# A change to a kernel

A Trainium2 kernel in raw Bass for eight cores. Each change is traced through the code before it is run; then its result is given, and at the end why.

## The inputs

The reference program's inputs, by name, type and shape, before any split over the cores:

~~~text
L0_attn_x: float32 [16, 256, 128]
L0_attn_in_proj_w: float32 [512, 128]
L0_attn_conv_w: float32 [256, 1, 4]
L0_attn_conv_b: float32 [256]
L0_attn_x_proj_w: float32 [40, 256]
L0_attn_dt_proj_w: float32 [256, 8]
L0_attn_dt_proj_b: float32 [256]
L0_attn_A_log: float32 [256, 16]
L0_attn_D: float32 [256]
L0_attn_out_proj_w: float32 [128, 256]
L0_attn_ln1_g: float32 [128]
L0_attn_ln1_b: float32 [128]
L0_attn_ln2_g: float32 [128]
L0_attn_ln2_b: float32 [128]
L0_attn_ffn_w1: float32 [512, 128]
L0_attn_ffn_b1: float32 [512]
L0_attn_ffn_w2: float32 [128, 512]
L0_attn_ffn_b2: float32 [128]
L0_ffn_Wg: float32 [8, 128, 512]
L0_ffn_Wu: float32 [8, 128, 512]
L0_ffn_Wd: float32 [8, 512, 128]
~~~

## The kernel

This version passes the check below. Parts that the changes do not touch are left out, as marked.

~~~python
from contextlib import ExitStack
import concourse.bass as bass
from concourse import mybir
F32 = mybir.dt.float32
F32R = mybir.dt.float32r
ALU = mybir.AluOpType
ACT = mybir.ActivationFunctionType
CORES = 8
P = 128
EPS = 1e-5
DMA = 16
TAPS = 4
NS = 16
# ... lines 14 to 32 left out
ACT_AT = {"split_hi 5": 2.5, "split_hi 6": 3, "split_down 0": 8.36, "split_down 1": 9, "split_hi 7": 9.39,
# ... lines 34 to 36 left out
POOL_AT = {"rsqrt 1 0": -0.89, "rsqrt 2 0": 4.11, "first 0": 5.5, "second 0": 7.25, "first 1": 9.11,
           "second 1": 11, "first 2": 14.5, "second 2": 15.74, "split_lo 5": 15.74, "first 3": 15.74,
           "split_lo 6": 15.74, "split_lo 7": 15.74, "split_down 0": 15.741, "residuals": 15.742,
           "rsqrt 1 1": 15.743, "split_down 1": 15.75, "split_down 2": 15.753, "split_down 3": 15.9,
           "split_down 4": 15.91, "rsqrt 2 1": 15.99, "split_down 5": 15.99, "split_down 6": 15.99,
           "split_down 7": 15.99}
def placed(table, start, end):
# ... lines 44 to 50 stand in the diff
    DI = win.shape[1] // 2
    NT = DI // P
    WIDE = NT * L
    FT = FF // P
    PAIRS = NE * FT // 2
# ... lines 56 to 61 stand in the diff
    NR = NS // 4
    TOTAL = NCH * NS
    SPLITS = range(PAIRS - 2, NCH * PAIRS - 2)
    assert DM == P and NT == 2 and NCH == 2 and NJ == 2 and WIDE == 512
    with ExitStack() as ctx:
        def sb(name, shape, dt=F32):
            return ctx.enter_context(nc.sbuf_tensor(name, shape, dt))
        def bank(name):
            return ctx.enter_context(nc.psum_tensor(name, [P, 512], F32))
        def sem(name):
            return ctx.enter_context(nc.semaphore(name))
        par = sb("par", [P, PACKED])
        a_neg = sb("a_neg", [P, NT, NS])
# ... lines 75 to 83 stand in the diff
        b2_rows = sb("b2_rows", [P, DM])
        w_stage = sb("w_stage", [P, STAGE_RING, 2, FF])
        w_hi = sb("w_hi", [P, NE, 2, FF], F32R)
        w_lo = sb("w_lo", [P, NE, 2, FF], F32R)
        w_down = sb("w_down", [P, NE, FF])
        ident = sb("ident", [P, P])
        ident_r = sb("ident_r", [P, P], F32R)
        diag_d = sb("diag_d", [P, NT, P])
        idle = sb("idle", [P, 256], mybir.dt.bfloat16)
        pick = sb("pick", [XP, BC])
        pick_r = sb("pick_r", [XP, BC], F32R)
        minus_half = sb("minus_half", [P, NJ])
        xf = sb("xf", [P, NCH, NJ, DM])
        xb = sb("xb", [P, NCH, NJ, DM])
        xn = sb("xn", [P, NCH, NJ, DM])
        xnT = sb("xnT", [P, NCH, TAPS - 1 + L])
        xc = sb("xc", [P, NCH, WIDE])
        sz = sb("sz", [P, NCH, WIDE])
# ... lines 102 to 108 stand in the diff
            dA = scans_only.enter_context(nc.sbuf_tensor("dA", [P, DA_RING, NT, L], F32))
            w = scans_only.enter_context(nc.sbuf_tensor("w", [P, W_RING, WIDE], F32))
        wd_hi = sb("wd_hi", [P, NE, FF], F32R)
        wd_lo = sb("wd_lo", [P, NE, FF], F32R)
        hm_hi = sb("hm_hi", [P, 2, 2 * L], F32R)
        hm_lo = sb("hm_lo", [P, 2, 2 * L], F32R)
# ... lines 115 to 121 stand in the diff
        hT = sb("hT", [P, L])
        fh = wconv
        x_hi = sb("x_hi", [P, NCH, L], F32R)
        x_lo = sb("x_lo", [P, NCH, L], F32R)
# ... lines 126 to 129 left out
        stats = sb("stats", [P, 4, NCH, NJ, 6])
        mv = sb("mv", [P, 4, NCH, NJ, 2])
        ve = sb("ve", [P, 4, NCH, NJ])
        rstd = sb("rstd", [P, 4, NCH, NJ])
        ps_g = [bank("ps_g0"), bank("ps_g1")]
        ps_u = [bank("ps_u0"), bank("ps_u1")]
        ps_m = bank("ps_m")
        ps_b = bank("ps_b")
        ps_c = bank("ps_c")
# ... lines 139 to 146 stand in the diff
        bc_stored, stored = sem("bc_stored"), sem("stored")
        b_loaded = [sem(f"b_loaded{r}") for r in range(B_RING)]
# ... lines 149 to 155 stand in the diff
        ln_var = [sem(f"ln_var{k}") for k in range(4)]
        ln_rstd = [sem(f"ln_rstd{k}") for k in range(4)]
        ln_done = [sem(f"ln_done{k}") for k in range(4)]
        turned = [sem(f"turned{k}") for k in range(4)]
        xnT_ready, conv_done, z_done, xc_ready, sz_ready = (
            sem("xnT_ready"), sem("conv_done"), sem("z_done"), sem("xc_ready"), sem("sz_ready"))
        xproj_done, bc_hi, bc_ready, dt_done = sem("xproj_done"), sem("bc_hi"), sem("bc_ready"), sem("dt_done")
        dt_ready, u_ready = sem("dt_ready"), sem("u_ready")
        b_spread, b_copied, bc_rows, c_spread = sem("b_spread"), sem("b_copied"), sem("bc_rows"), sem("c_spread")
        w_first, dA_ready, w_ready, scanned, read_out, y_summed, dx_added, first_added, second_added, quad_added = (
            sem("w_first"), sem("dA_ready"), sem("w_ready"), sem("scanned"), sem("read_out"), sem("y_summed"), sem("dx_added"),
            sem("first_added"), [sem("second_added_pool"), sem("second_added_dve")], sem("quad_added"))
        y2_ready, out_done, x1_ready, xs_ready, hT_ready, xs1_ready = (
            sem("y2_ready"), sem("out_done"), sem("x1_ready"), sem("xs_ready"), sem("hT_ready"), sem("xs1_ready"))
        ffn1_done, fh_ready, ffn2_done, x2_ready = sem("ffn1_done"), sem("fh_ready"), sem("ffn2_done"), sem("x2_ready")
        x_hi_ready, x_lo_ready = sem("x_hi_ready"), sem("x_lo_ready")
        gates_full, ups_full, silu_ready, hm_ready, hm_hi_ready, hm_lo_ready, down_done = (
            sem("gates_full"), sem("ups_full"), sem("silu_ready"), sem("hm_ready"), sem("hm_hi_ready"),
            sem("hm_lo_ready"), sem("down_done"))
        yT_ready, res_ready = sem("yT_ready"), sem("res_ready")
        def col(name, k=0):
            return par[:, PACK[name][0] + k:PACK[name][0] + k + 1]
        def tile(t):
            return slice(t * L, (t + 1) * L)
        def blk(j):
            return slice(j * P, (j + 1) * P)
        def split_turn(e):
            return (e - SPLITS.start // 2) % NE
        def slot(c, n):
            return hc[:, (n + c * (n // 4)) % HC_RING, :]
        def since(eng, s, value):
            if value > 0:
                eng.wait_ge(s, value)
        def twice(a):
            return a.unsqueeze(1).to_broadcast([P, NT, L])
        def both(a):
            return a.rearrange("p (t l) -> p t l", t=NT)
        block = ctx.enter_context(nc.Block())
        @block.sync
        def _(sp):
            def load_expert(e):
                since(sp, w_hi_made, e - STAGE_RING + 1)
                since(sp, w_lo_made, e - STAGE_RING + 1)
                slot = w_stage[:, e % STAGE_RING, :, :]
                done = stage_loaded[e % STAGE_RING]
                sp.dma_start(slot[:, 0, :], wg[e, :, :]).then_inc(done, DMA)
                sp.dma_start(slot[:, 1, :], wu[e, :, :]).then_inc(done, DMA)
            def load_down(e):
                sp.dma_start(w_down[:, e, :].rearrange("p (k d) -> p k d", d=DM),
                             wd[e, :, :].rearrange("(k p) d -> p k d", p=P)).then_inc(wd_loaded[e], DMA)
            def store_bc(c):
                sp.wait_ge(bc_rows, c + 1)
                sp.dma_start(bc_dram[c, :, :], bc_raw[:, :]).then_inc(bc_stored, DMA)
                sp.wait_ge(bc_stored, DMA * (c + 1))
            def load_b(c, q):
                g = c * NQ + q
                since(sp, w_ready, 2 * (g - B_RING) + 1)
                sp.dma_start(b_rep[:, g % B_RING, :].rearrange("p (i l) -> p i l", i=2),
                             bc_dram[c, 2 * q:2 * q + 2, :].unsqueeze(0).to_broadcast([P, 2, L])
                             ).then_inc(b_loaded[g % B_RING], DMA)
            def load_c(q):
                since(sp, read_out, NS + 2 * (q - C_RING + 1) if q >= C_RING else 0)
                sp.dma_start(c_rep[:, q % C_RING, :].rearrange("p (i l) -> p i l", i=2),
                             bc_dram[1, NS + 2 * q:NS + 2 * q + 2, :].unsqueeze(0).to_broadcast([P, 2, L])
                             ).then_inc(c_loaded[q % C_RING], DMA)
# ... lines 221 to 244 stand in the diff
            for q in range(NQ):
                load_b(1, q)
                load_c(q)
                if q == NQ - 3:
                    load_expert(6)
                    load_expert(7)
            for c in range(NCH):
                store(c)
            sp.wait_ge(stored, DMA * NCH)
        @block.tensor
        def _(pe):
            mm = nc.tensor.matmul
            def turn(k, c, dst, src):
                for j in range(NJ):
                    last = nc.tensor.transpose(dst[:, blk(j)], src[:, blk(j)], ident[:, :])
                last.then_inc(turned[k], 1)
            def wake(times, dst):
                pe.wait_ge(zeroed, 1)
                for _ in range(times):
                    mm(dst[:, 0:256], idle[:, 0:P], idle[:, :], start=True, stop=True)
            def turn1(c):
                pe.wait_ge(ln_done[0], c + 1)
                pe.wait_ge(ident_made, 1)
                turn(0, c, ps_g[c], xn[:, c, :, :].rearrange("p j d -> p (j d)"))
            def conv(c, t):
                if t == 0:
                    pe.wait_ge(xnT_ready, c + 1)
                since(pe, xc_ready, NT * (c - 1) + t + 1)
                for k in range(TAPS):
                    pe.wait_ge(wconv_made, k + 1)
                    last = mm(ps_u[t][:, 0:L], wconv[:, k, blk(t)], xnT[:, c, k:k + L],
                              start=(k == 0), stop=(k == TAPS - 1))
# ... lines 277 to 283 stand in the diff
                last.then_inc(z_done, 1)
# ... lines 285 to 302 stand in the diff
                              start=True, stop=True)
                last.then_inc(s, 1)
            def spread_b():
                pe.wait_ge(bc_ready, 1)
                spread(ps_b, 0, 0, b_spread)
# ... lines 308 to 314 stand in the diff
                if q == 0:
                    pe.wait_ge(dt_ready, NT)
                    pe.wait_ge(diag_made, NT)
                    for t in range(NT):
                        mm(ps_y[:, tile(t)], diag_d[:, t, :], xc[:, 0, tile(t)], start=(t == 0), stop=False)
                for n in (2 * q, 2 * q + 1):
                    pe.wait_ge(read_out, n + 1)
                    mm(ps_y[:, :], ident[:, :], slot(0, n), start=False, stop=n == NS - 1).then_inc(y_summed, 1)
            def sum_quad(r):
# ... lines 324 to 326 left out
                mm(ps_y[:, :], ident[:, :], slot(1, 4 * r), start=(r == 0), stop=(r == NR - 1)).then_inc(y_summed, 1)
            def add_in(a, dst):
                for j in range(NJ):
                    mm(dst[:, blk(j)], ident[:, :], a[:, j, :], start=(j == 0), stop=False)
            def out_proj(c, dst):
# ... lines 332 to 334 left out
                pe.wait_ge(tailw_loaded, 3 * DMA)
                for j in range(NJ):
                    for t in range(NT):
                        last = mm(dst[:, blk(j)], y2[:, t * L + j * P:t * L + (j + 1) * P], wout_sb[:, t, :],
                                  start=(c == 1 and j == 0 and t == 0), stop=(j == NJ - 1 and t == NT - 1))
                last.then_inc(out_done, 1)
            def turn23(k, c, dst):
                pe.wait_ge(ln_done[k], c + 1)
                turn(k, c, dst, xn[:, c, :, :].rearrange("p j d -> p (j d)"))
            def ffn1(c, f, dst):
                if f == 0:
                    pe.wait_ge(hT_ready, c + 1)
                mm(dst[:, 0:L], w1_sb[:, blk(f)], hT[:, :], start=True, stop=True).then_inc(ffn1_done, 1)
            def ffn2(c, f, dst):
                pe.wait_ge(fh_ready, FFT * c + f + 1)
                for j in range(NJ):
                    last = mm(dst[:, blk(j)], fh[:, f, blk(j)], w2_sb[:, f, :], start=(c == 1 and f == 0 and j == 0),
                              stop=(f == FFT - 1 and j == NJ - 1))
                if f == FFT - 1:
                    last.then_inc(ffn2_done, 1)
            def up(c, p):
                g, (e, half) = c * PAIRS + p, divmod(p, 2)
                pe.wait_ge(w_lo_made, e + 1)
                pe.wait_ge(w_hi_made, e + 1)
                if p == 0:
                    pe.wait_ge(x_hi_ready, c + 1)
                since(pe, hm_ready, g - 1)
                for part, dst, s in ((0, ps_g[p % 2], gates_full), (1, ps_u[p % 2], ups_full)):
                    for i in range(2):
                        f = blk(2 * half + i)
                        mm(dst[:, tile(i)], w_lo[:, e, part, f], x_hi[:, c, :], start=True, stop=False)
                        mm(dst[:, tile(i)], w_hi[:, e, part, f], x_hi[:, c, :], start=False, stop=False)
                        if p == 0 and part == 0 and i == 0:
                            pe.wait_ge(x_lo_ready, c + 1)
                        last = mm(dst[:, tile(i)], w_hi[:, e, part, f], x_lo[:, c, :], start=False, stop=True)
                    last.then_inc(s, 1)
            def down(c, p):
                g, (e, half) = c * PAIRS + p, divmod(p, 2)
                acc = ps_m[:, 0:L]
                if p == 0:
                    if c == 0:
                        pe.wait_ge(bc_ready, NCH)
# ... lines 377 to 387 left out
                for i in range(2):
                    f, t, stop = blk(2 * half + i), tile(i), g in (PAIRS - 1, SPLITS.stop - 1) and i == 1
                    if split:
                        mm(acc, wd_hi[:, e, f], hm_hi[:, p % 2, t], start=False, stop=False)
                        mm(acc, wd_hi[:, e, f], hm_lo[:, p % 2, t], start=False, stop=False)
                        last = mm(acc, wd_lo[:, e, f], hm_hi[:, p % 2, t], start=False, stop=stop)
                    else:
                        last = mm(acc, w_down[:, e, f], hm[:, p % 2, t], start=False, stop=stop)
                last.then_inc(down_done, 1)
            def down_turned(p, dst):
# ... lines 398 to 400 left out
                e, half = divmod(p, 2)
                pe.wait_ge(wd_loaded[e], DMA)
                for i in range(2):
                    for j in range(NJ):
                        last = mm(dst[:, blk(j)], hm[:, p % 2, i * L + j * P:i * L + (j + 1) * P],
                                  w_down[:, e, blk(2 * half + i)], start=(p == PAIRS - 2 and i == 0 and j == 0),
                                  stop=(p == PAIRS - 1 and i == 1 and j == NJ - 1))
                last.then_inc(down_done, 1)
            def add_turned(dst):
                pe.wait_ge(yT_ready, NCH)
                for j in range(NJ):
                    mm(dst[:, blk(j)], yT[:, blk(j)], ident[:, :], start=False, stop=False)
            def turn4(c, dst):
                pe.wait_ge(yT_ready, c + 1)
                turn(3, c, dst, yT)
# ... lines 416 to 428 stand in the diff
            z(0)
            z(1)
            spread_c(1)
            for q in range(NQ):
                sum_y(q)
                if q + 2 < NQ:
                    spread_c(q + 2)
# ... lines 436 to 442 stand in the diff
            pe.wait_ge(dt_ready, NT * NCH)
            turn23(1, 0, ps_u[0])
            pe.wait_ge(xs_ready, 1)
            add_in(xs[:, 0, :].rearrange("p (j d) -> p j d", d=DM), ps_g[0])
            wake(3, ps_m)
            for f, dst in enumerate((ps_g[1], ps_u[1], ps_m)):
                ffn1(0, f, dst)
# ... lines 450 to 453 left out
            wake(20, ps_m)
            turn23(2, 0, ps_g[1])
            wake(7, ps_m)
# ... lines 457 to 482 left out
        def _(act):
            fn = nc.scalar.activation
            def evac1(c):
                act.wait_ge(turned[0], c + 1)
                act.wait_ge(par_loaded, DMA)
                fn(xnT[:, c, TAPS - 1:], ps_g[c][:, 0:L], ACT.Identity, scale=col("g1"), bias=col("b1")).then_inc(xnT_ready, 1)
            def silu_x(c, t):
                act.wait_ge(conv_done, NT * c + t + 1)
                fn(xc[:, c, tile(t)], ps_u[t][:, 0:L], ACT.Silu, bias=col("conv_b", t)).then_inc(xc_ready, 1)
            def silu_z(c):
                act.wait_ge(z_done, c + 1)
                fn(sz[:, c, :], ps_g[c][:, :], ACT.Silu).then_inc(sz_ready, 1)
            def softplus(c):
                nc.scalar.preload_act_table_set("softplus")
                act.wait_ge(dt_done, c + 1)
                for t in range(NT):
                    fn(dt[:, c, tile(t)], ps_dt[c][:, tile(t)], ACT.Softplus, bias=col("dt_b", t)).then_inc(dt_ready, 1)
                nc.scalar.preload_act_table_set("exp_and_others")
            def exps(c, n):
                g = c * NS + n
# ... lines 503 to 521 stand in the diff
            def relu(c, f, src):
                act.wait_ge(ffn1_done, FFT * c + f + 1)
                since(act, ffn2_done, c)
                fn(fh[:, f, :], src[:, 0:L], ACT.Relu, bias=col("ffn_b1", f)).then_inc(fh_ready, 1)
            def split_x(c, src):
                act.wait_ge(turned[2], c + 1)
                fn(x_hi[:, c, :], src[:, 0:L], ACT.Copy).then_inc(x_hi_ready, 1)
            def split_hi(e):
                act.wait_ge(stage_loaded[e % STAGE_RING], 2 * DMA * (e // STAGE_RING + 1))
                fn(w_hi[:, e, :, :], w_stage[:, e % STAGE_RING, :, :], ACT.Copy).then_inc(w_hi_made, 1)
            def split_down(k):
                e = (SPLITS.start // 2 + k) % NE
                act.wait_ge(scanned, TOTAL)
                act.wait_ge(wd_loaded[e], DMA)
                fn(wd_hi[:, e, :], w_down[:, e, :], ACT.Copy).then_inc(wd_hi_made, 1)
            def silu(c, p):
                g = c * PAIRS + p
                act.wait_ge(gates_full, g + 1)
                since(act, hm_ready, g - 1)
                fn(sg[:, p % 2, :], ps_g[p % 2][:, :], ACT.Silu).then_inc(silu_ready, 1)
            def hm_high(g):
                act.wait_ge(hm_ready, g + 1)
                if g - 2 in SPLITS:
                    act.wait_ge(down_done, g - 1)
                    act.wait_ge(hm_lo_ready, g - 1 - SPLITS.start)
                fn(hm_hi[:, g % 2, :], hm[:, g % 2, :], ACT.Copy).then_inc(hm_hi_ready, 1)
            def take_sum(c):
# ... lines 549 to 570 stand in the diff
                        silu_x(1, t)
# ... lines 572 to 579 stand in the diff
            for n in range(NS):
                exps(1, n)
            nc.scalar.preload_act_table_set("silu_and_others")
            for g in range(NCH * PAIRS):
# ... lines 584 to 587 left out
                for name, numbers in placed(ACT_AT, g, g + 1):
                    if name == "split_hi":
                        split_hi(*numbers)
# ... lines 591 to 602 left out
        def _(dve):
            tt, ts, stt = nc.vector.tensor_tensor, nc.vector.tensor_scalar, nc.vector.scalar_tensor_tensor
            def ln_stats(k, c, src):
                for j in range(NJ):
                    last = nc.vector.bn_stats(stats[:, k, c, j, :], src[:, blk(j)])
                last.then_inc(ln_steps[k], 1)
                dve.wait_ge(ln_steps[k], 2 * c + 1)
                for j in range(NJ):
                    last = nc.vector.bn_aggr(mv[:, k, c, j, :], stats[:, k, c, j, :])
                last.then_inc(ln_steps[k], 1)
                dve.wait_ge(ln_steps[k], 2 * c + 2)
                ts(ve[:, k, c, :], mv[:, k, c, :, 1], EPS, None, ALU.add).then_inc(ln_var[k], 1)
            def ln_norm(k, c, dst, src):
                dve.wait_ge(ln_rstd[k], c + 1)
                for j in range(NJ):
                    last = ts(dst[:, j, :], src[:, blk(j)], mv[:, k, c, j, 0:1], rstd[:, k, c, j:j + 1],
                              ALU.subtract, ALU.mult)
                return last
# ... lines 621 to 625 left out
            def evac1(c):
                dve.wait_ge(turned[0], c + 1)
                dve.wait_ge(par_loaded, DMA)
                ts(xnT[:, c, TAPS - 1:], ps_g[c][:, 0:L], col("g1"), col("b1"), ALU.mult, ALU.add).then_inc(xnT_ready, 1)
            def norm1_end(c):
# ... lines 631 to 656 stand in the diff
                dve.wait_ge(dA_ready, g + 1)
                dve.wait_ge(*((w_ready, g) if g else (w_first, 1)))
                since(dve, read_out, g - H_RING + 1)
                nc.vector.tensor_tensor_scan(h[:, g % H_RING, :], dA[:, g % DA_RING, :, :].rearrange("p t l -> p (t l)"),
                                             w[:, g % W_RING, :], 0.0, ALU.mult, ALU.add).then_inc(scanned, 1)
            def read(c, n):
# ... lines 663 to 682 left out
                tt(both(slot(c, n)), both(h[:, g % H_RING, :]), twice(c_pair[:, tile(n % 2)]), ALU.mult).then_inc(read_out, 1)
# ... lines 684 to 689 left out
            def add_quad(r):
                dve.wait_ge(first_added, r + 1)
                if r == NR - 1:
                    dve.wait_ge(read_out, TOTAL)
                    tt(slot(1, 4 * r + 2), slot(1, 4 * r + 2), slot(1, 4 * r + 3), ALU.add).then_inc(second_added[1], 1)
# ... lines 695 to 697 left out
                tt(slot(1, 4 * r), slot(1, 4 * r), slot(1, 4 * r + 2), ALU.add).then_inc(quad_added, 1)
            def gate(c):
# ... lines 700 to 702 left out
                if c:
                    for t in range(NT):
                        stt(y2[:, tile(t)], xc[:, c, tile(t)], col("D", t), ps_y[:, tile(t)], ALU.mult, ALU.add).then_inc(dx_added, 1)
                    dve.wait_ge(dx_added, NT)
                tt(y2[:, :], y2[:, :] if c else ps_y[:, :], sz[:, c, :], ALU.mult).then_inc(y2_ready, 1)
            def norm2(c, src):
                dve.wait_ge(out_done, c + 1)
                if c:
                    tt(x1[:, :], flat(c), src[:, 0:L], ALU.add).then_inc(x1_ready, 1)
# ... lines 712 to 717 left out
            def residuals(src):
                dve.wait_ge(xb_ready, 1)
                tt(xs[:, 0, :], xb[:, 0, :, :].rearrange("p j d -> p (j d)"), src[:, 0:L], ALU.add).then_inc(xs_ready, 1)
            def norm3(c, src):
                dve.wait_ge(ffn2_done, c + 1)
                if c:
                    dve.wait_ge(xs1_ready, 1)
                    tt(x1[:, :], xs[:, c, :], src[:, 0:L], ALU.add).then_inc(x2_ready, 1)
# ... lines 726 to 731 left out
            def evac2(c, src):
                dve.wait_ge(turned[1], c + 1)
                ts(hT[:, :], src[:, 0:L], col("g2"), col("b2"), ALU.mult, ALU.add).then_inc(hT_ready, 1)
            def relu(c, f, src):
                dve.wait_ge(ffn1_done, FFT * c + f + 1)
                ts(fh[:, f, :], src[:, 0:L], col("ffn_b1", f), 0.0, ALU.add, ALU.max).then_inc(fh_ready, 1)
            def split_hi(e):
                dve.wait_ge(stage_loaded[e % STAGE_RING], 2 * DMA * (e // STAGE_RING + 1))
                nc.vector.tensor_copy(w_hi[:, e, :, :], w_stage[:, e % STAGE_RING, :, :]).then_inc(w_hi_made, 1)
            def high_x(c, src):
                dve.wait_ge(turned[2], c + 1)
                nc.vector.tensor_copy(x_hi[:, c, :], src[:, 0:L]).then_inc(x_hi_ready, 1)
            def split_x(c, src):
                dve.wait_ge(x_hi_ready, c + 1)
                tt(x_lo[:, c, :], src[:, 0:L], x_hi[:, c, :].bitcast(F32), ALU.subtract).then_inc(x_lo_ready, 1)
            def times(c, p):
# ... lines 748 to 752 left out
                else:
                    since(dve, down_done, g - 1)
                tt(hm[:, p % 2, :], sg[:, p % 2, :], ps_u[p % 2][:, :], ALU.mult).then_inc(hm_ready, 1)
            def hm_low(g):
# ... lines 757 to 759 left out
                tt(hm_lo[:, g % 2, :], hm[:, g % 2, :], hm_hi[:, g % 2, :].bitcast(F32), ALU.subtract).then_inc(hm_lo_ready, 1)
            def norm4(c, src):
                if c == 0:
                    dve.wait_ge(turned[3], 1)
                else:
                    dve.wait_ge(down_done, NCH * PAIRS)
                ln_stats(3, c, src[:, 0:L])
# ... lines 767 to 796 stand in the diff
                for name, numbers in placed(DVE_AT, start, end):
                    if name == "scan":
                        scan(1, *numbers)
                    if name == "read":
# ... lines 801 to 805 left out
                    if name == "norm2":
                        norm2(1, ps_b)
# ... lines 808 to 838 left out
            for g in range(NCH * PAIRS):
# ... lines 840 to 844 left out
            norm4(1, ps_b)
            norm4_end(1, ps_b)
        @block.gpsimd
        def _(pool):
            tt = nc.gpsimd.tensor_tensor
# ... lines 850 to 855 stand in the diff
                q = c * NQ + n // 2
                if q == 0:
                    pool.wait_ge(b_copied, 1)
                else:
                    pool.wait_ge(b_loaded[q % B_RING], DMA * (q // B_RING + (q % B_RING > 0)))
                since(pool, scanned, g - W_RING + 1)
                tt(both(w[:, g % W_RING, :]), both(u[:, c, :]), twice(b_rep[:, q % B_RING, tile(n % 2)]),
                   ALU.mult).then_inc(w_ready, 1)
            def add(r, first, s):
                n = 4 * r + first
                pool.wait_ge(read_out, NS + n + 2)
                tt(slot(1, n), slot(1, n), slot(1, n + 1), ALU.add).then_inc(s, 1)
            def add_bias():
                pool.wait_ge(b2_loaded, DMA)
                for c in range(NCH):
                    pool.wait_ge(x_loaded[c], DMA)
                    tt(xb[:, c, :, :], xf[:, c, :, :], b2_rows[:, :].unsqueeze(1).to_broadcast([P, NJ, DM]),
                       ALU.add).then_inc(xb_ready, 1)
            def residuals():
                pool.wait_ge(xb_ready, NCH)
                pool.wait_ge(x1_ready, 1)
                tt(xs[:, 1, :], x1[:, :], xb[:, 1, :, :].rearrange("p j d -> p (j d)"), ALU.add).then_inc(xs1_ready, 1)
            def split_lo(e):
                pool.wait_ge(w_hi_made, e + 1)
                tt(w_lo[:, e, :, :], w_stage[:, e % STAGE_RING, :, :], w_hi[:, e, :, :].bitcast(F32),
                   ALU.subtract).then_inc(w_lo_made, 1)
            def split_down(k):
                e = (SPLITS.start // 2 + k) % NE
                pool.wait_ge(wd_hi_made, k + 1)
                tt(wd_lo[:, e, :], w_down[:, e, :], wd_hi[:, e, :].bitcast(F32), ALU.subtract).then_inc(wd_lo_made, 1)
            nc.gpsimd.memset(minus_half[:, :], -0.5).then_inc(consts_made, 1)
            nc.gpsimd.memset(ident[:, :], 0.0).then_inc(pick_steps, 1)
# ... lines 888 to 890 left out
            nc.gpsimd.affine_select(out=ident[:, :], in_=ident[:, :], compare_op=ALU.not_equal, fill=1.0,
                                    base=0, pattern=[[-1, P]], channel_multiplier=1).then_inc(ident_made, 1)
            rsqrt(0, 0)
            for part in range(2):
                nc.gpsimd.affine_select(out=pick[:, :], in_=pick[:, :], compare_op=ALU.not_equal, fill=1.0,
                                        base=-part * LO, pattern=[[-1, BC]], channel_multiplier=1).then_inc(pick_steps, 1)
                pool.wait_ge(pick_steps, 3 + part)
            pool.wait_ge(ident_made, 1)
# ... lines 899 to 909 stand in the diff
                if n >= 0:
                    dbx(1, n)
                for name, numbers in placed(POOL_AT, n, n + 1):
# ... lines 913 to 918 left out
                    if name == "split_lo":
                        split_lo(*numbers)
# ... lines 921 to 926 left out
def kernel(L0_attn_x, L0_attn_in_proj_w, L0_attn_conv_w, L0_attn_conv_b, L0_attn_x_proj_w, L0_attn_dt_proj_w,
# ... lines 928 to 930 left out
    import numpy as np
    import concourse.bacc as bacc
    from concourse.bass_utils import run_bass_kernel_spmd
    def channels(a, tail=1):
        a = np.asarray(a).reshape(-1, P, tail)
        return a.transpose(1, 0, 2).reshape(P, -1)
    parts = {
        "g1": channels(L0_attn_ln1_g), "b1": channels(L0_attn_ln1_b),
        "g2": channels(L0_attn_ln2_g), "b2": channels(L0_attn_ln2_b),
        "conv_b": channels(L0_attn_conv_b), "dt_b": channels(L0_attn_dt_proj_b), "D": channels(L0_attn_D),
        "ffn_b1": channels(L0_attn_ffn_b1), "A_log": channels(L0_attn_A_log, NS),
    }
# ... lines 943 to 958 stand in the diff
        "ffn_b2": np.broadcast_to(np.asarray(L0_attn_ffn_b2), (P, P)),
        "wg": np.asarray(L0_ffn_Wg), "wu": np.asarray(L0_ffn_Wu), "wd": np.asarray(L0_ffn_Wd),
    }
    shared = {k: np.ascontiguousarray(v) for k, v in shared.items()}
    x = np.asarray(L0_attn_x)
    per = x.shape[0] // CORES
    in_maps = [{"x": np.ascontiguousarray(x[i * per:(i + 1) * per]), **shared} for i in range(CORES)]
    nc = bacc.Bacc("TRN2", target_bir_lowering=False, num_devices=1, dynamic_dma_scratch_size=1024)
    args = {k: nc.dram_tensor(k, v.shape, mybir.dt.from_np(v.dtype), kind="ExternalInput").ap()
            for k, v in in_maps[0].items()}
    out = nc.dram_tensor("out", in_maps[0]["x"].shape, F32, kind="ExternalOutput").ap()
    bc_dram = nc.dram_tensor("bc_dram", (per, 2 * NS, x.shape[1]), F32).ap()
    build(nc, **args, bc_dram=bc_dram, out=out)
    r = run_bass_kernel_spmd(nc, in_maps, core_ids=list(range(CORES)))
    return np.concatenate([r.results[i]["out"] for i in range(CORES)], axis=0)
~~~

## The check

Each version is built for the chip and then run in the instruction-level simulator with its race detector on. The run must end, and the outputs must be finite and agree with the reference within bounds. A version can fail by a data race, a semaphore race, a deadlock, NaN or inf, wrong values, a read of memory that it has not written, or a refusal by the build. The simulator fills memory that was never written with NaN and refuses most reads of bytes that still belong to an earlier tile. The race detector takes semaphore waits and drains, with what follows from them, as order. Queue order serves between TensorE's matmuls and transposes, except in the row-tile case below; on another engine it does not order a compute instruction's write after an earlier compute instruction's read, whatever the distance. It also counts as data races, when nothing orders them, two engines on one PSUM bank and 32-partition quadrant, reads included; two matmuls from different row tiles of one tiling mode into one bank and quadrant; and two Pool instructions in which different Q7 cores both read or both write the same 16 partitions, the cores being counted from each operand's start partition. A wait on an engine's compute instruction covers its earlier compute instructions. Most reads of SBUF or PSUM bytes last written under another tensor's name are refused, padding included.

## Change 1, to the kernel above

~~~diff
--- before.py
+++ after.py
@@ -44,7 +44,7 @@
     for key in sorted((k for k, at in table.items() if start <= at < end), key=table.get):
         name, *numbers = key.split()
         yield name, [int(n) for n in numbers]
-def build(nc, x, packed, conv_rows, win, xproj, dtproj, wout, w1, w2, ffn_b2, wg, wu, wd, bc_dram, out):
+def build(nc, x, packed, conv_rows, win, xproj, rank_w, wout, w1, w2, ffn_b2, wg, wu, wd, bc_dram, out):
     NCH, L, DM = x.shape
     NE, _, FF = wg.shape
     NJ = L // P
@@ -56,6 +56,7 @@
     FFT = w1.shape[1] // P
     BC = 2 * NS
     XP = xproj.shape[1]
+    RANK = rank_w.shape[0]
     LO = 64
     DA_RING, W_RING, H_RING, HC_RING, STAGE_RING, B_RING, C_RING = 14, 6, 3, 4, 3, 4, 4
     NQ = NS // 2
@@ -75,9 +76,9 @@
         win_sb = sb("win_sb", [P, 2 * DI])
         wconv = sb("wconv", [P, TAPS, DI])
         xproj_sb = sb("xproj_sb", [P, NT, XP])
-        dtw = sb("dtw", [XP, DI])
-        dtw_hi = sb("dtw_hi", [XP, DI], F32R)
-        dtw_lo = sb("dtw_lo", [XP, DI], F32R)
+        ones = sb("ones", [1, P])
+        wdt = sb("wdt", [P, NT, DI])
+        bc_raw = sb("bc_raw", [BC, L])
         wout_sb = sb("wout_sb", [P, NT, DM])
         w1_sb = sb("w1_sb", [P, FFT * P])
         w2_sb = sb("w2_sb", [P, FFT, DM])
@@ -102,7 +103,6 @@
         bc = sb("bc", [XP, NCH, L], F32R)
         dt = sb("dt", [P, NCH, WIDE])
         u = sb("u", [P, NCH, WIDE])
-        bc_raw = dtw[0:BC, :]
         b_rep = sb("b_rep", [P, B_RING, 2 * L])
         c_rep = sb("c_rep", [P, C_RING, 2 * L])
         with ExitStack() as scans_only:
@@ -115,7 +115,8 @@
         assert 2 * NE * FF + 4 * 2 * L == (DA_RING + W_RING) * WIDE
         h = sb("h", [P, H_RING, WIDE])
         hc = sb("hc", [P, HC_RING, WIDE])
-        conv_sb = hc[:, 0:2, :].rearrange("p a b -> p (a b)")
+        conv_row = hc[0:1, 0:2, :].rearrange("p a b -> p (a b)")
+        rank_sb = hc[0:RANK, 2, :]
         y2 = win_sb
         x1 = sb("x1", [P, L])
         xs = dt[:, :, 0:L]
@@ -139,8 +140,8 @@
         ps_y = bank("ps_y")
         ps_cs = [ps_c, ps_b]
         ps_dt = [ps_y, ps_u[0]]
-        par_loaded, conv_loaded, win_loaded = sem("par_loaded"), sem("conv_loaded"), sem("win_loaded")
-        xproj_loaded, dtw_loaded, tailw_loaded, b2_loaded, xb_ready = sem("xproj_loaded"), sem("dtw_loaded"), sem("tailw_loaded"), sem("b2_loaded"), sem("xb_ready")
+        par_loaded, conv_loaded, win_loaded, winz_loaded = sem("par_loaded"), sem("conv_loaded"), sem("win_loaded"), sem("winz_loaded")
+        xproj_loaded, rank_loaded, tailw_loaded, b2_loaded, xb_ready = sem("xproj_loaded"), sem("rank_loaded"), sem("tailw_loaded"), sem("b2_loaded"), sem("xb_ready")
         x_loaded = [sem(f"x_loaded{c}") for c in range(NCH)]
         stage_loaded = [sem(f"stage_loaded{r}") for r in range(STAGE_RING)]
         wd_loaded = [sem(f"wd_loaded{e}") for e in range(NE)]
@@ -149,7 +150,7 @@
         c_loaded = [sem(f"c_loaded{r}") for r in range(C_RING)]
         zeroed, ident_made, consts_made, pick_steps = sem("zeroed"), sem("ident_made"), sem("consts_made"), sem("pick_steps")
         a_exp, a_made, diag_made = sem("a_exp"), sem("a_made"), sem("diag_made")
-        wconv_made, dtw_split = sem("wconv_made"), sem("dtw_split")
+        taps_spread, wconv_made, wdt_done, wdt_ready = sem("taps_spread"), sem("wconv_made"), sem("wdt_done"), sem("wdt_ready")
         w_hi_made, w_lo_made = sem("w_hi_made"), sem("w_lo_made")
         wd_hi_made, wd_lo_made = sem("wd_hi_made"), sem("wd_lo_made")
         ln_steps = [sem(f"ln_steps{k}") for k in range(4)]
@@ -221,24 +222,25 @@
             def store(c):
                 sp.wait_ge(res_ready, c + 1)
                 sp.dma_start(out[c, :, :].rearrange("(j p) d -> p j d", p=P), res[:, c, :, :]).then_inc(stored, DMA)
-            for c in range(NCH):
+            def load_x(c):
                 sp.dma_start(xf[:, c, :, :], x[c, :, :].rearrange("(j p) d -> p j d", p=P)).then_inc(x_loaded[c], DMA)
-                if c == 0:
-                    sp.dma_start(win_sb[:, :], win).then_inc(win_loaded, DMA)
+            load_x(0)
+            sp.dma_start(win_sb[:, 0:DI], win[:, 0:DI]).then_inc(win_loaded, DMA)
+            load_x(1)
             sp.dma_start(xproj_sb[:, :, :], xproj.rearrange("(t p) n -> p t n", p=P)).then_inc(xproj_loaded, DMA)
-            sp.dma_start(dtw[:, :], dtproj).then_inc(dtw_loaded, DMA)
+            sp.dma_start(win_sb[:, DI:2 * DI], win[:, DI:2 * DI]).then_inc(winz_loaded, DMA)
             for e in range(STAGE_RING):
                 load_expert(e)
             store_bc(0)
             for q in range(1, B_RING):
                 load_b(0, q)
-            for e in range(STAGE_RING, 6):
-                load_expert(e)
             sp.dma_start(wout_sb[:, :, :], wout.rearrange("(t p) n -> p t n", p=P)).then_inc(tailw_loaded, DMA)
             sp.dma_start(w1_sb[:, :], w1).then_inc(tailw_loaded, DMA)
             sp.dma_start(w2_sb[:, :, :], w2.rearrange("(k p) n -> p k n", p=P)).then_inc(tailw_loaded, DMA)
             for q in range(B_RING, NQ):
                 load_b(0, q)
+            for e in range(STAGE_RING, 6):
+                load_expert(e)
             for e in range(NE):
                 load_down(e)
             store_bc(1)
@@ -277,7 +279,7 @@
                 last.then_inc(conv_done, 1)
             def z(c):
                 pe.wait_ge(xnT_ready, c + 1)
-                pe.wait_ge(win_loaded, DMA)
+                pe.wait_ge(winz_loaded, DMA)
                 for t in range(NT):
                     last = mm(ps_g[c][:, tile(t)], win_sb[:, DI + t * P:DI + (t + 1) * P],
                               xnT[:, c, TAPS - 1:], start=True, stop=True)
@@ -285,18 +287,30 @@
             def x_proj(c):
                 pe.wait_ge(xc_ready, NT * (c + 1))
                 pe.wait_ge(xproj_loaded, DMA)
-                since(pe, bc_ready, c)
+                pe.wait_ge(wdt_ready, 1)
+                since(pe, bc_rows, c)
                 for t in range(NT):
                     last = mm(ps_m[0:XP, 0:L], xproj_sb[:, t, :], xc[:, c, tile(t)], start=(t == 0), stop=(t == NT - 1))
                 last.then_inc(xproj_done, 1)
-            def dt_proj(c):
-                pe.wait_ge(bc_ready, c + 1)
-                pe.wait_ge(dtw_split, 2)
-                since(pe, xc_ready, NT * NCH * c)
+            def spread_taps():
+                pe.wait_ge(zeroed, 2)
+                pe.wait_ge(conv_loaded, DMA)
+                for i, dst in enumerate((ps_b, ps_c)):
+                    mm(dst[:, :], ones[:, :], conv_row[:, i * WIDE:(i + 1) * WIDE], start=True, stop=True).then_inc(taps_spread, 1)
+            def fold_dt():
+                pe.wait_ge(rank_loaded, DMA)
                 for t in range(NT):
-                    mm(ps_dt[c][:, tile(t)], dtw_hi[:, blk(t)], bc[:, c, :], start=True, stop=False)
-                    last = mm(ps_dt[c][:, tile(t)], dtw_lo[:, blk(t)], bc[:, c, :], start=False, stop=True)
-                last.then_inc(dt_done, 1)
+                    last = mm(ps_m[:, tile(t)], rank_sb[:, blk(t)], rank_sb[:, DI:2 * DI], start=True, stop=True)
+                last.then_inc(wdt_done, 1)
+            def dt_proj(c, k):
+                pe.wait_ge(xc_ready, NT * c + k + 1)
+                if k == 0:
+                    pe.wait_ge(wdt_ready, 1)
+                for t in range(NT):
+                    last = mm(ps_dt[c][:, tile(t)], wdt[:, k, blk(t)], xc[:, c, tile(k)], start=(k == 0 and t == 0),
+                              stop=(k == NT - 1 and t == NT - 1))
+                if k == NT - 1:
+                    last.then_inc(dt_done, 1)
             def spread(dst, c, n0, s):
                 for i in range(2):
                     last = mm(dst[:, tile(i)], pick_r[:, n0 + i:n0 + i + 1].to_broadcast([XP, P]), bc[:, c, :],
@@ -308,7 +322,7 @@
             def spread_c(q):
                 pe.wait_ge(bc_ready, 1)
                 if q == 1:
-                    pe.wait_ge(w_first, 1)
+                    pe.wait_ge(b_copied, 1)
                 since(pe, read_out, 2 * (q - 1))
                 spread(ps_cs[q % 2], 0, NS + 2 * q, c_spread)
             def sum_y(q):
@@ -416,13 +430,17 @@
             def front(c):
                 for t in range(NT):
                     conv(c, t)
-            wake(22, ps_b)
+            wake(12, ps_y)
+            spread_taps()
+            fold_dt()
+            wake(4, ps_y)
             turn1(0)
-            wake(6, ps_b)
+            wake(3, ps_y)
             front(0)
+            dt_proj(0, 0)
             turn1(1)
+            dt_proj(0, 1)
             x_proj(0)
-            dt_proj(0)
             spread_b()
             spread_c(0)
             front(1)
@@ -436,7 +454,8 @@
                 if q == 2:
                     x_proj(1)
                 if q == 3:
-                    dt_proj(1)
+                    for k in range(NT):
+                        dt_proj(1, k)
             out_proj(0, ps_g[0])
             pe.wait_ge(bc_rows, NCH)
             wake(24, ps_m)
@@ -503,19 +522,21 @@
                 act.wait_ge(dt_ready, NT * (c + 1))
                 if n == 0 and c == 0:
                     act.wait_ge(a_made, 1)
-                    act.wait_ge(zeroed, 3)
+                    act.wait_ge(zeroed, 4)
                 since(act, scanned, g - DA_RING + 1)
                 for t in range(NT):
                     last = fn(dA[:, g % DA_RING, t, 1:L], dt[:, c, t * L + 1:(t + 1) * L], ACT.Exp,
                               scale=a_neg[:, t, n:n + 1])
                 last.then_inc(dA_ready, 1)
             def copy_b():
-                act.wait_ge(b_spread, 1)
+                act.wait_ge(w_first, 1)
                 fn(b_rep[:, 0, L:2 * L], ps_b[:, L:2 * L], ACT.Copy).then_inc(b_copied, 1)
-            def take_bc(c):
-                act.wait_ge(bc_ready, c + 1)
-                since(act, bc_stored, DMA * c)
-                fn(bc_raw[:, :], ps_m[0:BC, 0:L], ACT.Copy).then_inc(bc_rows, 1)
+            def take_wdt():
+                act.wait_ge(wdt_done, 1)
+                fn(wdt[:, :, :].rearrange("p t n -> p (t n)"), ps_m[:, :], ACT.Copy).then_inc(wdt_ready, 1)
+            def diag(t):
+                act.wait_ge(ident_made, 1)
+                fn(diag_d[:, t, :], ident[:, :], ACT.Copy, scale=col("D", t)).then_inc(diag_made, 1)
             def evac2(c, src):
                 act.wait_ge(turned[1], c + 1)
                 fn(hT[:, :], src[:, 0:L], ACT.Identity, scale=col("g2"), bias=col("b2")).then_inc(hT_ready, 1)
@@ -549,22 +570,28 @@
                 act.wait_ge(down_done, (PAIRS, SPLITS.stop)[c])
                 since(act, turned[3], c)
                 fn(yT[:, :], ps_m[:, 0:L], ACT.Copy).then_inc(yT_ready, 1)
+            act.dma_start(conv_row[:, :], conv_rows).then_inc(conv_loaded, DMA)
             act.dma_start(par[:, :], packed).then_inc(par_loaded, DMA)
-            act.dma_start(conv_sb, conv_rows).then_inc(conv_loaded, DMA)
+            act.dma_start(rank_sb[:, :], rank_w).then_inc(rank_loaded, DMA)
             act.dma_start(b2_rows[:, :], ffn_b2).then_inc(b2_loaded, DMA)
             nc.scalar.preload_act_table_set("exp_and_others")
             act.wait_ge(par_loaded, DMA)
             lo, hi = PACK["A_log"]
             fn(a_neg[:, :, :].rearrange("p t n -> p (t n)"), par[:, lo:hi], ACT.Exp).then_inc(a_exp, 1)
             nc.scalar.preload_act_table_set("silu_and_others")
+            take_wdt()
             evac1(0)
             for t in range(NT):
+                diag(t)
+            for t in range(NT):
                 silu_x(0, t)
-            take_bc(0)
             softplus(0)
-            copy_b()
             for n in range(NS):
                 exps(0, n)
+                if n == 0:
+                    copy_b()
+                if n == 5:
+                    split_hi(2)
                 if n == 9:
                     nc.scalar.preload_act_table_set("silu_and_others")
                     for t in range(NT):
@@ -572,8 +599,6 @@
                     silu_z(0)
                     silu_z(1)
                     nc.scalar.preload_act_table_set("exp_and_others")
-                if n == 12:
-                    take_bc(1)
             softplus(1)
             for e in range(3, 5):
                 split_hi(e)
@@ -631,26 +656,22 @@
                 ln_norm(0, c, xn[:, c, :, :], flat(c)).then_inc(ln_done[0], 1)
             def scale_taps():
                 dve.wait_ge(win_loaded, DMA)
-                dve.wait_ge(conv_loaded, DMA)
                 for k in range(TAPS):
-                    tt(wconv[:, k, :], win_sb[:, 0:DI], conv_sb[:, k * DI:(k + 1) * DI], ALU.mult).then_inc(wconv_made, 1)
-            def split_dtw():
-                dve.wait_ge(dtw_loaded, DMA)
-                nc.vector.tensor_copy(dtw_hi[:, :], dtw[:, :]).then_inc(dtw_split, 1)
-                dve.wait_ge(dtw_split, 1)
-                tt(dtw_lo[:, :], dtw[:, :], dtw_hi[:, :].bitcast(F32), ALU.subtract).then_inc(dtw_split, 1)
+                    dve.wait_ge(taps_spread, k // 2 + 1)
+                    tt(wconv[:, k, :], win_sb[:, 0:DI], (ps_b, ps_c)[k // 2][:, tile(k % 2)], ALU.mult).then_inc(wconv_made, 1)
             def split_bc(c):
                 dve.wait_ge(xproj_done, c + 1)
                 nc.vector.tensor_copy(bc[:, c, :], ps_m[0:XP, 0:L]).then_inc(bc_hi, 1)
                 dve.wait_ge(bc_hi, c + 1)
                 tt(bc[LO:XP, c, :], ps_m[LO:XP, 0:L], bc[LO:XP, c, :].bitcast(F32), ALU.subtract).then_inc(bc_ready, 1)
+                since(dve, bc_stored, DMA * c)
+                nc.vector.tensor_copy(bc_raw[:, :], ps_m[0:BC, 0:L]).then_inc(bc_rows, 1)
             def dt_x(c):
                 dve.wait_ge(dt_ready, NT * (c + 1))
                 tt(u[:, c, :], dt[:, c, :], xc[:, c, :], ALU.mult).then_inc(u_ready, 1)
             def dbx():
                 dve.wait_ge(u_ready, 1)
                 dve.wait_ge(b_spread, 1)
-                dve.wait_ge(b_copied, 1)
                 tt(both(w[:, 0, :]), both(u[:, 0, :]), twice(ps_b[:, 0:L]), ALU.mult).then_inc(w_first, 1)
             def scan(c, n):
                 g = c * NS + n
@@ -767,30 +788,25 @@
             def norm4_end(c, src):
                 ln_norm(3, c, res[:, c, :, :], src[:, 0:L]).then_inc(res_ready, 1)
             nc.vector.memset(idle[:, :], 0.0).then_inc(zeroed, 1)
+            nc.vector.memset(ones[:, :], 1.0).then_inc(zeroed, 1)
             nc.vector.memset(dA[:, :, :, 0:1], 0.0).then_inc(zeroed, 1)
             nc.vector.memset(xnT[:, :, 0:TAPS - 1], 0.0).then_inc(zeroed, 1)
             norm1(0)
             norm1_end(0)
             scale_taps()
             norm1(1)
+            dve.wait_ge(a_exp, 1)
+            ts(a_neg[:, :, :], a_neg[:, :, :], -1.0, None, ALU.mult).then_inc(a_made, 1)
             norm1_end(1)
-            split_dtw()
             split_hi(0)
             evac1(1)
-            split_hi(1)
-            dve.wait_ge(par_loaded, DMA)
-            dve.wait_ge(ident_made, 1)
-            for t in range(NT):
-                ts(diag_d[:, t, :], ident[:, :], col("D", t), None, ALU.mult).then_inc(diag_made, 1)
             split_bc(0)
-            split_hi(2)
-            dve.wait_ge(a_exp, 1)
-            ts(a_neg[:, :, :], a_neg[:, :, :], -1.0, None, ALU.mult).then_inc(a_made, 1)
-            dt_x(0)
             dbx()
             for q in range(NQ):
                 scans(0, q)
                 reads(0, q)
+                if q == 0:
+                    split_hi(1)
                 if q == 3:
                     split_bc(1)
             def beside(start, end):
@@ -850,6 +866,9 @@
             def rsqrt(k, c):
                 pool.wait_ge(ln_var[k], c + 1)
                 tt(rstd[:, k, c, :], ve[:, k, c, :], minus_half[:, :], ALU.pow).then_inc(ln_rstd[k], 1)
+            def dt_x(c):
+                pool.wait_ge(dt_ready, NT * (c + 1))
+                tt(u[:, c, :], dt[:, c, :], xc[:, c, :], ALU.mult).then_inc(u_ready, 1)
             def dbx(c, n):
                 g = c * NS + n
                 pool.wait_ge(u_ready, c + 1)
@@ -899,11 +918,14 @@
             nc.gpsimd.tensor_copy(pick_r[:, :], pick[:, :]).then_inc(consts_made, 1)
             nc.gpsimd.tensor_copy(ident_r[:, :], ident[:, :]).then_inc(consts_made, 1)
             rsqrt(0, 1)
-            add_bias()
-            for e in range(3):
-                split_lo(e)
+            split_lo(0)
+            dt_x(0)
             for n in range(1, NS):
                 dbx(0, n)
+                if n == 4:
+                    add_bias()
+                if n in (6, 10):
+                    split_lo((n - 2) // 4)
             for e in range(3, 5):
                 split_lo(e)
             for n in range(-1, NS):
@@ -943,16 +965,14 @@
     xp = np.asarray(L0_attn_x_proj_w)
     dtw = np.asarray(L0_attn_dt_proj_w).T
     rank = dtw.shape[0]
-    half = np.concatenate([xp[rank:], xp[:rank]], axis=0)
+    half = xp[rank:]
     gap = np.zeros_like(xp, shape=(64 - len(half), xp.shape[1]))
-    no_bc = np.zeros_like(dtw, shape=(len(half) - rank, dtw.shape[1]))
-    no_gap = np.zeros_like(dtw, shape=(64 - len(half), dtw.shape[1]))
     shared = {
         "packed": np.concatenate([parts[k] for k in PACK], axis=1),
-        "conv_rows": np.broadcast_to(np.asarray(L0_attn_conv_w).reshape(-1, TAPS).T.reshape(1, -1), (P, TAPS * 2 * P)),
+        "conv_rows": np.asarray(L0_attn_conv_w).reshape(-1, TAPS).T.reshape(1, -1),
         "win": np.asarray(L0_attn_in_proj_w).T,
         "xproj": np.concatenate([half, gap, half], axis=0).T,
-        "dtproj": np.concatenate([no_bc, dtw, no_gap, no_bc, dtw], axis=0),
+        "rank_w": np.concatenate([xp[:rank], dtw], axis=1),
         "wout": np.asarray(L0_attn_out_proj_w).T,
         "w1": np.asarray(L0_attn_ffn_w1).T,
         "w2": np.asarray(L0_attn_ffn_w2).T,
~~~

### Trace

1. The hunks in order.
- `build` and `kernel` take `rank_w`; `RANK = rank_w.shape[0]`.
- SBUF: `dtw`, `dtw_hi`, `dtw_lo` go; `ones` [1,128], `wdt` [128,2,256], `bc_raw` [32,256] come. `conv_row` and `rank_sb` are views of `hc` slots 0-1 and 2.
- Semaphores: `winz_loaded`, `rank_loaded`, `taps_spread`, `wdt_done`, `wdt_ready` come; `dtw_loaded`, `dtw_split` go.
- SP: win load in halves; experts 3-5 load later.
- PE: new `spread_taps` (ps_b, ps_c), `fold_dt` (ps_m), `dt_proj(c, k)` (ps_y, ps_u[0]); changed waits in `z`, `x_proj`, `spread_c`; wakes move to ps_y.
- ACT: `copy_b` waits `w_first`; `take_wdt`, `diag` added; `take_bc` removed; `split_hi(2)` after `exps(0, 5)`.
- DVE: taps read from PSUM; `split_bc` writes `bc_raw`; `diag_d` and `dt_x(0)` leave; `split_hi(1)` moves after quad 0, `split_hi(2)` leaves.
- Pool: `dt_x(0)`, `add_bias` at n=4, `split_lo(1)` and `split_lo(2)` at n=6 and 10.
- Host: `half = xp[rank:]`, new row layouts.

2. Space. Per partition, three tensors of 1024 bytes leave (3072); 512 + 2048 + 1024 = 3584 arrive. Growth is 448 bytes, since `xproj_sb` shrinks by 64 with XP (104 to 96), and the total cannot be formed.

3. Shapes. `conv_rows` is [1, 4*256]; `conv_row` is 2*512. `rank_w` is [rank, 256+256]; `rank_sb` is [RANK, 512]. `half` has 32 rows, `gap` 32, so XP = 96 and the low copy starts at LO = 64. These fit.

4. `hc` reuse. DVE's first reads overwrite slots 0 to 2. Is PE done with them? DVE waits `taps_spread` 2 in `scale_taps` for slots 0-1. For slot 2, `split_bc(0)` waits `xproj_done`, a PE instruction later than `fold_dt`. Ordered, and all under the name `hc`.

5. Taps. `ones` is the second `zeroed` increment and `pe.wait_ge(zeroed, 2)` covers it; dA is now third, xnT fourth, and `act.wait_ge(zeroed, 4)` follows. Tap k sits in bank k//2, `tile(k % 2)`; tap 3 is ps_c columns 256-511, from `conv_row` 768-1023. DVE on ps_b overlaps PE only on other banks, such as ps_c. PE returns to ps_b in `spread_b` after `bc_ready`, a later DVE instruction. `tensor_tensor` has one PSUM input, which the Trainium skill's PSUM page allows.

6. Folded dt. `fold_dt` gives ps_m[p, tile(t)] = sum over r of xp[r, t*128+p] * dtw[r, d]. ACT copies it into `wdt`, and `x_proj` waits `wdt_ready` before reusing ps_m. In `dt_proj`, k=0 t=0 starts and clears the bank bits; k=0 t=1 overwrites clear bits; k=1 adds to both halves. By the Trainium skill's PSUM page, `first_mm` clears the bank over the written quadrants, so the sum is right. `turn1(1)` in between goes to ps_g[1]. For c=1, k=0 waits `xc_ready` 3, the increment of `silu_x(1, 0)`, the reader of ps_u[0].

7. `bc_raw`. DVE copies it after `bc_ready`, so `bc_ready` no longer protects ps_m. `x_proj(1)` waits `bc_rows` 1, and `pe.wait_ge(bc_rows, NCH)` precedes `wake(24, ps_m)`. The second copy waits `bc_stored` 16. Closed by those lines.

8. First dBx. `dt_x(0)` on Pool waits `dt_ready` 2, increments `u_ready`; DVE `dbx` waits it, reads ps_b, increments `w_first`; ACT's `copy_b` then reads ps_b and increments `b_copied`; `spread_c(1)` waits that. No bank is shared at once. Pool's `dbx(0, 1)` needs `b_copied`, which needs `exps(0, 0)` only. No cycle: Pool's earlier `split_lo(0)` needs only DVE's `split_hi(0)`, ahead of `split_bc(0)`.

9. `w_hi_made` now has two engines making experts 1 and 2. Does anything order them?
- DVE: `split_hi(0)` (increment 1), then `split_bc(0)`, `dbx`, `scans(0, 0)`, `reads(0, 0)`, then `split_hi(1)`.
- ACT: `exps(0, 0)`, `copy_b` (waits `w_first`), `exps(0, 1)` to `exps(0, 5)`, then `split_hi(2)`.
`w_first` comes from `dbx`, before `split_hi(1)`. In `exps`, `since(act, scanned, g - DA_RING + 1)` with g=5 is 5-14+1 = -8, no wait. `split_hi(2)` itself waits `stage_loaded[2]` at 32, from SP loads of the first three experts, which wait on nothing of DVE. So ACT's increment may precede DVE's second.

10. Who consumes value 2? Pool at n=6 runs `split_lo(1)`, with `pool.wait_ge(w_hi_made, e + 1)` = 2. Either `split_hi(1)` or `split_hi(2)` can bring the count from 1 to 2. If ACT's comes first, Pool reads `w_hi[:, 1]` while DVE has not written it. Does another wait of Pool cover DVE's copy? `dbx(0, 6)` has `since(pool, scanned, 6 - 6 + 1)`: scanned 1, the scan of n=0, ahead of `split_hi(1)`. `b_loaded[3]` and `b_copied` come from SP and ACT and follow only earlier DVE work (`bc_rows`, `w_first`). `add_bias` at n=4 waits only loads. Nothing covers it.

11. At the other end, `split_lo(2)` waits 3 at n=10; `dbx(0, 10)` has waited scanned 5, which is after `split_hi(1)`, and 3 then needs both increments. That one is sound. `load_expert(3)` waits 1: ACT's increment follows `w_first` and so DVE's `split_hi(0)`; sound as well. `load_expert(4)` waits `w_hi_made` 2 with the same ambiguity, and `w_lo_made` 2 inherits it.

12. Did the old placement have this? There `split_hi(0..2)` were all DVE, ahead of `dbx`, and ACT's `split_hi(3)` followed through `dt_proj(1)`; the increments were in a chain. The change breaks that chain between DVE's 1 and ACT's 2.

13. Remaining: `z` waits `winz_loaded`, and `scale_taps` waits `win_loaded` for its half. `diag` waits `ident_made`, and ACT has already waited `par_loaded`. SP's `load_b(0, 7)` waits `w_ready` 7 before expert 3; Pool reaches that without experts 3-5, so there is no deadlock.

14. Weighing. The sole fault found is the wait for `w_hi_made` 2, in `split_lo(1)` and in `load_expert(4)`, which two unordered increments from DVE and ACT can meet. A data race on `w_hi[:, 1]` is the same fault seen at the memory; the count itself is ambiguous first. It holds whatever the timing, because the detector goes by order. The forecast is a semaphore race.

Verdict before the run: it fails with a semaphore race (chance of passing: 9 in 100).

### Result

The version failed with a semaphore race.

~~~text
SemaphoreRace: Pool (I-2174) waits for semaphore $143 w_hi_made >= 2, which can be met by Activation (I-1198) (incremented it to 2) and also by DVE (I-1585) (incremented it to 3): on hardware the wait may pass after either.
~~~

## Trying a fix

Steps 9 and 10 found this: the Pool's wait for `w_hi_made` 2 is `split_lo(1)`, Activation's I-1198 is `split_hi(2)`, and DVE's I-1585 is `split_hi(1)`. The repair tried here puts DVE's increment first, so Activation waits for 2 before its own split; this also mends `load_expert(4)`.

~~~diff
--- before.py
+++ after.py
@@ -592,4 +592,5 @@
                     copy_b()
                 if n == 5:
+                    act.wait_ge(w_hi_made, 2)
                     split_hi(2)
                 if n == 9:
~~~

Only DVE can now bring the count to 2, and Activation's increment to 3 follows it. The new risk is a cycle, but `split_hi(1)` follows only quad 0, which needs the first two exps and `copy_b`, all ahead of the new wait. No space is added. What remains is a second fault that this race hid, perhaps on left-out lines or over the moved PSUM uses; the printed lines show none. Chance of passing: 84 in 100.

The patched version passed the check.

The run confirms that Activation's wait for 2 removes the race and brings no deadlock; the patched version was not run on a chip. It cures the fault, since `split_lo(1)` can now pass only after DVE's copy. It gives up the freedom of `split_hi(2)` and the later exps to run ahead of `split_hi(1)`, though the two copies touch different experts. `load_expert(4)` is covered by the same wait.

## Why change 1 failed

The rule comes from the message: two increments that nothing orders can each meet one wait. The code makes it harmful: Pool can subtract `w_hi[:, 1]` before DVE has written it, so a chip could make a wrong `w_lo[:, 1]` (not run). Before the change, DVE made experts 0, 1 and 2 in its own order, ahead of Activation's first copy, which protected each value of the count.

The trace in hindsight. The forecast was right, by the right cause. Steps 9 and 10 decided it, and their sums hold when recounted: 5-14+1 is -8, and `dbx(0, 6)` asks `scanned` 1. In step 11, `dbx(0, 10)` does ask `scanned` 5. Step 4 is sound: `taps_spread` 2 covers slots 0-1 and `xproj_done` covers slot 2. Two wordings are wrong without harm to the conclusion: step 1, like the text of the try, says quad 0 where `q` counts pairs (`NQ = NS // 2`), and step 8 says that `dbx(0, 1)` needs, through `b_copied`, `exps(0, 0)` only, though `copy_b` also waits for `w_first`, as that step says just before. In the simulated run ACT's increment came before DVE's second, the order that step 9 held possible. Step 11's remark on `load_expert(4)` concerns the same counter, and in the patched version its wait for 2 is met by DVE's copy alone. Step 2's space total could not be formed; the left-out lines hid the rest of the buffers.

To carry over. When a change moves one of several increments of a shared counter to another engine, list for each wait value which increments can supply it. Check that each increment which the wait is not meant to count is ordered after the wait or after the increments that it counts, or give it its own semaphore.
